# A change to a kernel

A Trainium2 kernel in Tile for eight cores. Each change is traced through the code before it is run; then its result is given, and at the end why.

## The inputs

From the reference program:

~~~python
kernel_name = 'mk_decoder_preln_d1_seqx_r4_672255'
~~~

The reference program's inputs, by name, type and shape, before any split over the cores:

~~~text
x: bfloat16 [32, 112, 256]
ctx_1024: bfloat16 [32, 375, 256]
L0_attn_W_qkv: bfloat16 [256, 768]
L0_attn_W_out: bfloat16 [256, 256]
L0_xattn_Wq: bfloat16 [256, 256]
L0_xattn_Wkv: bfloat16 [256, 512]
L0_xattn_Wo: bfloat16 [256, 256]
L0_xattn_rel_bias: bfloat16 [32, 16]
L0_ffn_router_w: bfloat16 [8, 256]
L0_ffn_gate_w: bfloat16 [8, 256, 512]
L0_ffn_gate_b: bfloat16 [8, 512]
L0_ffn_up_w: bfloat16 [8, 256, 512]
L0_ffn_up_b: bfloat16 [8, 512]
L0_ffn_down_w: bfloat16 [8, 512, 256]
L0_ffn_down_b: bfloat16 [8, 256]
~~~

## The kernel

This version passes the check below.

~~~python
import numpy as np
import ml_dtypes
import concourse.bass as bass
from concourse import mybir
BF = mybir.dt.bfloat16
F32 = mybir.dt.float32
AF = mybir.ActivationFunctionType
OP = mybir.AluOpType
AX = mybir.AxisListType
PSUM = bass.MemoryType.PSUM
B, S, D, KC, H = 4, 112, 256, 375, 16
T = B * S
CH = [(0, 128), (128, 128), (256, 119)]
RUNS = [[15, 0], [14, 21], [13, 48], [12, 66], [11, 80], [10, 89], [9, 96], [8, 100], [7, 104], [6, 105], [5, 106],
        [4, 107], [3, 108], [2, 109], [1, 110], [0, 111], [17, 112], [18, 113], [19, 114], [20, 115], [21, 116],
        [22, 117], [23, 118], [24, 119], [25, 123], [26, 127], [27, 134], [28, 143], [29, 157], [30, 175], [31, 202]]
NF = 512
NWARM = 8
MULC = (0, 1, 2)
ORDER = [8 * g + 2 * r + p for r in range(4) for g in range(2) for p in range(2)]
def input_shard_spec():
    sh = (("core_a", "core_b", "hbm"), None, None)
    return {"x": sh, "ctx_1024": sh}
def _table(parts):
    off, o = {}, 0
    for n, a in parts.items():
        off[n] = (o, a.shape[1])
        o += a.shape[1]
    return np.concatenate(list(parts.values()), 1).astype(ml_dtypes.bfloat16), off
def _consts():
    c = {}
    c["ident"] = np.eye(128, dtype=np.float32)
    j = np.zeros((128, 112), np.float32)
    j[np.arange(112), 111 - np.arange(112)] = 1
    c["rev"] = j
    k = np.arange(128)[:, None]
    q = np.arange(112)[None, :]
    c["cmask"] = np.where((k <= q) & (k > q - 64), 0.0, -1e30).astype(np.float32)
    d = {}
    oh = np.zeros((32, NF), np.float32)
    for n, (bk, i0) in enumerate(RUNS):
        i1 = RUNS[n + 1][1] if n + 1 < len(RUNS) else NF
        oh[bk, i0:i1] = 1
    d["oh"] = oh
    sel = np.zeros((32, 8 * 128), np.float32)
    for e in range(8):
        sel[e, e * 128:(e + 1) * 128] = 1
    d["sel"] = sel
    return _table(c), _table(d)
def kernel(tc, ins, outs):
    nc = tc.nc
    (cb_np, off), (db_np, off2) = _consts()
    cdram = nc.inline_tensor(cb_np, name="cbtab")
    ddram = nc.inline_tensor(db_np, name="dbtab")
    fscr = [nc.dram_tensor(f"fscr{i}", [H, NF], BF) for i in range(2)]
    x, ctx = ins["x"], ins["ctx_1024"]
    V, A, G, PE = nc.vector, nc.scalar, nc.gpsimd, nc.tensor
    with tc.tile_pool(name="per", bufs=1) as per, tc.tile_pool(name="wk", bufs=3) as wk:
        x_sb = per.tile([S, B, D], BF, name="x_sb")
        nc.sync.dma_start(out=x_sb[:], in_=x.rearrange("b s d -> s b d"))
        relb = per.tile([32, H], BF, name="relb")
        nc.scalar.dma_start(out=relb[:], in_=ins["L0_xattn_rel_bias"][:, :])
        cb2 = per.tile([32, db_np.shape[1]], BF, name="cb2")
        nc.scalar.dma_start(out=cb2[:], in_=ddram[:, :])
        cb = per.tile([128, cb_np.shape[1]], BF, name="cb")
        nc.scalar.dma_start(out=cb[:], in_=cdram[:, :])
        wqkv = per.tile([128, 2, 768], BF, name="wqkv")
        nc.sync.dma_start(out=wqkv[:], in_=ins["L0_attn_W_qkv"].rearrange("(k p) n -> p k n", p=128))
        A.preload_act_table_set("natural_log_exp_and_others")
        ctx_sb = per.tile([128, 12, D], BF, name="ctx_sb")
        cf = ctx.rearrange("b k d -> (b k) d")
        nc.sync.dma_start(out=ctx_sb[:, 0:4, :], in_=cf[0:512, :].rearrange("(c p) d -> p c d", p=128))
        wkv = per.tile([128, 2, 512], BF, name="wkv")
        nc.sync.dma_start(out=wkv[:], in_=ins["L0_xattn_Wkv"].rearrange("(k p) n -> p k n", p=128))
        w256 = {}
        for n in ["L0_xattn_Wq", "L0_attn_W_out", "L0_xattn_Wo"]:
            w256[n] = per.tile([128, 2, 256], BF, name=n)
            nc.sync.dma_start(out=w256[n][:], in_=ins[n].rearrange("(k p) n -> p k n", p=128))
        nc.sync.dma_start(out=ctx_sb[:, 4:8, :], in_=cf[512:1024, :].rearrange("(c p) d -> p c d", p=128))
        nc.sync.dma_start(out=ctx_sb[:, 8:11, :], in_=cf[1024:1408, :].rearrange("(c p) d -> p c d", p=128))
        nc.sync.dma_start(out=ctx_sb[:92, 11, :], in_=cf[1408:1500, :])
        rw = per.tile([8, D], BF, name="rw")
        nc.sync.dma_start(out=rw[:], in_=ins["L0_ffn_router_w"][:, :])
        gbr = per.tile([64, 128], BF, name="gbr")
        nc.sync.dma_start(out=gbr[:32, :], in_=ins["L0_ffn_gate_b"].rearrange("e (c p) -> (e c) p", p=128))
        nc.sync.dma_start(out=gbr[32:, :], in_=ins["L0_ffn_up_b"].rearrange("e (c p) -> (e c) p", p=128))
        db = per.tile([8, D], BF, name="db")
        nc.sync.dma_start(out=db[:], in_=ins["L0_ffn_down_b"][:, :])
        wg = per.tile([128, 8, 2, 512], BF, name="wg")
        wu = per.tile([128, 8, 2, 512], BF, name="wu")
        wd = per.tile([128, 8, 4, 256], BF, name="wd")
        def C(n, p=128):
            o, w = off[n]
            return cb[:p, o:o + w]
        def C2(n, p=32):
            o, w = off2[n]
            return cb2[:p, o:o + w]
        ident, rev, cm0 = C("ident"), C("rev", 112), C("cmask", S)
        warm = per.tile([128, 512], BF, name="warm")
        V.memset(warm[:], 0.0)
        eps = per.tile([128, 1], F32, name="eps")
        V.memset(eps[:], 1e-5)
        identf = per.tile([112, 112], F32, name="identf")
        va = per.tile([S, B, H, 17], BF, name="va")
        vx = per.tile([128, B, 3, H, 17], BF, name="vx")
        ctxT = per.tile([128, 2, 1536], BF, name="ctxT")
        kxT = per.tile([128, 2, 1536], BF, name="kxT")
        G.memset(va[:, :, :, 16:17], 1.0)
        G.memset(vx[:, :, :, :, 16:17], 1.0)
        G.memset(ctxT[:, :, 1500:], 0.0)
        NP = 5
        Pbuf = [per.tile([128, H * S + 16], BF, name=f"P{i}") for i in range(NP)]
        for p in Pbuf:
            G.memset(p[:, H * S:], 0.0)
        pcount = [0]
        EBm = per.tile([128, 3, H, S], BF, name="EBm")
        x2 = per.tile([S, B, D], F32, name="x2")
        x3 = per.tile([S, B, D], F32, name="x3")
        wqm = per.tile([128, 2, 2, 256], BF, name="wqm")
        wxm = per.tile([128, 2, 2, 256], BF, name="wxm")
        G.memset(wqm[:], 0.0)
        G.memset(wxm[:], 0.0)
        q2 = per.tile([128, 2, B, 2, S], BF, name="q2")
        kT = per.tile([128, 2, T], BF, name="kT")
        xnT = per.tile([128, 2, T], BF, name="xnT")
        xn3T = per.tile([128, 2, T], BF, name="xn3T")
        rwT = per.tile([128, 2, 8], F32, name="rwT")
        gub = per.tile([128, 64], F32, name="gub")
        gates = per.tile([S, B, 8], F32, name="gates")
        gT = per.tile([8, T + 16], BF, name="gT")
        G.memset(gT[:], 0.0)
        def newton_rsqrt(dst, var, tag, n):
            vv = wk.tile([S, n], F32, name="nv" + tag)
            t1 = wk.tile([S, n], F32, name="nt" + tag)
            I32 = mybir.dt.int32
            V.tensor_scalar(out=vv[:], in0=var, scalar1=1e-5, scalar2=None, op0=OP.add)
            V.tensor_scalar(out=t1[:].bitcast(I32), in0=vv[:].bitcast(I32), scalar1=1, scalar2=None, op0=OP.logical_shift_right)
            V.tensor_scalar(out=dst.bitcast(I32), in0=t1[:].bitcast(I32), scalar1=-1, scalar2=0x5F3759DF, op0=OP.mult, op1=OP.add)
            for _ in range(3):
                V.tensor_tensor(out=t1[:], in0=dst, in1=dst, op=OP.mult)
                V.scalar_tensor_tensor(out=t1[:], in0=t1[:], scalar=-0.5, in1=vv[:], op0=OP.mult, op1=OP.mult)
                V.scalar_tensor_tensor(out=dst, in0=t1[:], scalar=1.5, in1=dst, op0=OP.add, op1=OP.mult)
        E = mybir.EngineType
        from contextlib import ExitStack
        with ExitStack() as es:
            pM = es.enter_context(tc.tile_pool(name="pM", bufs=2, space=PSUM))
            pO = es.enter_context(tc.tile_pool(name="pO", bufs=2, space=PSUM))
            es2 = ExitStack()
            pS = es2.enter_context(tc.tile_pool(name="pS", bufs=2, space=PSUM))
            def misc(shape, dt):
                return pM.tile(shape, dt, name="misc")
            evi = [0]
            def evac(out, in_, eng=None):
                if eng is None:
                    eng = "AV"[evi[0] % 2]
                    evi[0] += 1
                (A.copy if eng == "A" else V.tensor_copy)(out=out, in_=in_)
            for i in range(2 * NWARM):
                wt = pS.tile([128, 2, 512], F32, name="Sp")
                wr = warm[:] if i < NWARM else x_sb[:, 0:2].rearrange("p b d -> p (b d)")
                PE.matmul(wt[:, 0, :], lhsT=wr[:, 0:128], rhs=wr, start=True, stop=True)
            relp = per.tile([32, 4, 2, 2], BF, name="relp")
            V.tensor_copy(out=relp[:], in_=relb[:].rearrange("b (g r p) -> b r g p", g=2, r=4, p=2))
            ft = misc([H, NF], F32)
            PE.matmul(ft[:], lhsT=relp[:].rearrange("b r g p -> b (r g p)"), rhs=C2("oh"), start=True, stop=True)
            fsb = per.tile([H, 2, NF], BF, name="fsb")
            A.copy(out=fsb[:, 0], in_=ft[:])
            A.activation(out=fsb[:, 1], in_=ft[:], func=AF.Exp)
            for i in range(2):
                nc.sync.dma_start(out=fscr[i][:, :], in_=fsb[:, i])
            for c, (o, n) in enumerate(CH):
                nc.sync.dma_start(out=EBm[:n, c], in_=bass.AP(tensor=fscr[int(c in MULC)], offset=o, ap=[[1, n], [NF, H], [1, S]]))
            for e in range(8):
                nc.sync.dma_start(out=wg[:, e], in_=ins["L0_ffn_gate_w"][e].rearrange("(k p) f -> p k f", p=128))
                nc.sync.dma_start(out=wu[:, e], in_=ins["L0_ffn_up_w"][e].rearrange("(k p) f -> p k f", p=128))
                nc.sync.dma_start(out=wd[:, e], in_=ins["L0_ffn_down_w"][e].rearrange("(k p) f -> p k f", p=128))
            st1 = per.tile([S, B, 6], F32, name="st1")
            mv1 = per.tile([S, B, 2], F32, name="mv1")
            rs1 = per.tile([S, B], F32, name="rs1")
            for b in range(B):
                V.bn_stats(out=st1[:, b], in_=x_sb[:, b])
            for b in range(B):
                V.bn_aggr(out=mv1[:, b], in_=st1[:, b])
            A.activation(out=rs1[:], in_=mv1[:, :, 1], func=AF.Ln, bias=eps[:S, :], scale=1.0)
            A.activation(out=rs1[:], in_=rs1[:], func=AF.Exp, scale=-0.5)
            for bb in range(2):
                tp = misc([128, 2, 2, S], BF)
                for i in range(2):
                    b = 2 * bb + i
                    xn = wk.tile([S, D], BF, name="xn")
                    V.tensor_scalar(out=xn[:], in0=x_sb[:, b], scalar1=mv1[:, b, 0:1], scalar2=rs1[:, b:b + 1], op0=OP.subtract, op1=OP.mult)
                    for k in range(2):
                        PE.transpose(tp[:, k, i, :], xn[:, 128 * k:128 * k + 128], ident[:S, :S])
                evac(xnT[:, :, 2 * bb * S:2 * (bb + 1) * S], tp[:].rearrange("p k i s -> p k (i s)"))
            for k in range(2):
                for par in range(2):
                    eng = V if k == 0 else G
                    eng.tensor_copy(out=wqm[:, par, k].rearrange("p (h j d) -> p h j d", j=2, d=16)[:, :, par],
                                    in_=wqkv[:, k, 0:256].rearrange("p (h j d) -> p h j d", j=2, d=16)[:, :, par])
                    G.tensor_copy(out=wxm[:, par, k].rearrange("p (h j d) -> p h j d", j=2, d=16)[:, :, par],
                                  in_=w256["L0_xattn_Wq"][:, k].rearrange("p (h j d) -> p h j d", j=2, d=16)[:, :, par])
            def qkv_q(g, par):
                ps = misc([128, 512], F32)
                for k in range(2):
                    PE.matmul(ps[:, :T], lhsT=wqm[:, par, k, 128 * g:128 * g + 128], rhs=xnT[:, k, :], start=k == 0, stop=k == 1)
                evac(q2[:, g, :, par, :], ps[:, :T].rearrange("p (b s) -> p b s", b=B))
            def qkv_k(g):
                ps = misc([128, 512], F32)
                for k in range(2):
                    PE.matmul(ps[:, :T], lhsT=wqkv[:, k, 256 + 128 * g:384 + 128 * g], rhs=xnT[:, k, :], start=k == 0, stop=k == 1)
                evac(kT[:, g, :], ps[:, :T])
            def qkv_v(bb):
                ps = misc([S, 2, D], F32)
                for i in range(2):
                    b = 2 * bb + i
                    for k in range(2):
                        PE.matmul(ps[:, i], lhsT=xnT[:, k, b * S:(b + 1) * S], rhs=wqkv[:, k, 512:], start=k == 0, stop=k == 1)
                evac(va[:, 2 * bb:2 * bb + 2, :, 0:16], ps[:].rearrange("p i (h d) -> p i h d", h=H))
            for g in range(2):
                for par in range(2):
                    qkv_q(g, par)
                qkv_k(g)
            def ctx_tr(i4):
                tp = misc([128, 2, 4, 128], BF)
                for j in range(4):
                    i = 4 * i4 + j
                    n = 128 if i < 11 else 92
                    for k in range(2):
                        PE.transpose(tp[:, k, j, :n], ctx_sb[:n, i, 128 * k:128 * k + 128], ident[:n, :n])
                w = 512 if i4 < 2 else 476
                evac(ctxT[:, :, 512 * i4:512 * i4 + w], tp[:].rearrange("p k j s -> p k (j s)")[:, :, :w], "V")
            def ctx_k(i, g):
                o = 512 * i
                ps = misc([128, 512], F32)
                for k in range(2):
                    PE.matmul(ps[:], lhsT=wkv[:, k, 128 * g:128 * g + 128], rhs=ctxT[:, k, o:o + 512], start=k == 0, stop=k == 1)
                evac(kxT[:, g, o:o + 512], ps[:], "A")
            vxf = vx[:].rearrange("p b c h d -> p (b c) h d")
            def ctx_v(j):
                ps = misc([128, 2, D], F32)
                for ii in range(2):
                    b, c = divmod(2 * j + ii, 3)
                    o = b * KC + CH[c][0]
                    for k in range(2):
                        PE.matmul(ps[:, ii], lhsT=ctxT[:, k, o:o + 128], rhs=wkv[:, k, 256:], start=k == 0, stop=k == 1)
                evac(vxf[:, 2 * j:2 * j + 2, :, 0:16], ps[:].rearrange("p i (h d) -> p i h d", h=H), "A")
            def ctx_gen():
                for i in range(3):
                    ctx_tr(i)
                    yield
                    for g in range(2):
                        ctx_k(i, g)
                        yield
                    for j in ((0,), (1, 2), (3, 4, 5))[i]:
                        ctx_v(j)
                        yield
            def bias_gen():
                V.tensor_copy(out=identf[:], in_=ident[:112, :112])
                tb = misc([128, 2, 8], BF)
                for k in range(2):
                    PE.transpose(tb[:, k, :], rw[:, 128 * k:128 * k + 128], ident[:8, :8])
                V.tensor_copy(out=rwT[:], in_=tb[:])
                yield
                tb = misc([128, 64], BF)
                PE.transpose(tb[:], gbr[:], ident[:64, :64])
                V.tensor_copy(out=gub[:], in_=tb[:])
                yield
            def transp(src, dst, perm, eng):
                tp = misc([128, 2, S], BF)
                for k in range(2):
                    PE.transpose(tp[:, k, :], src[:, 128 * k:128 * k + 128], perm)
                evac(dst, tp[:], eng)
            def normalise(O):
                On = wk.tile([S, D], BF, name="On")
                rc = wk.tile([S, H], F32, name="rc")
                V.reciprocal(out=rc[:], in_=O[:S, :, 16])
                V.tensor_tensor(out=On[:].rearrange("p (h d) -> p h d", h=H), in0=O[:S, :, 0:16],
                                in1=rc[:].unsqueeze(2).to_broadcast([S, H, 16]), op=OP.mult)
                return On
            def outproj(OT, w, res, dst):
                ps = misc([S, D], F32)
                for k in range(2):
                    PE.matmul(ps[:], lhsT=OT[:, k, :], rhs=w256[w][:, k, :], start=k == 0, stop=k == 1)
                V.tensor_tensor(out=dst, in0=ps[:], in1=res, op=OP.add)
            def stats(src, tag):
                st = wk.tile([S, 6], F32, name="st" + tag)
                mv = wk.tile([S, 2], F32, name="mv" + tag)
                V.bn_stats(out=st[:], in_=src)
                V.bn_aggr(out=mv[:], in_=st[:])
                return mv
            qxs = {}
            def chain_S(b, O):
                On = normalise(O)
                yield
                OT = wk.tile([128, 2, S], BF, name="OT")
                transp(On, OT[:], ident[:S, :S], "V")
                yield
                outproj(OT, "L0_attn_W_out", x_sb[:, b], x2[:, b])
                mv = stats(x2[:, b], "2")
                rs = wk.tile([S, 1], F32, name="rs2")
                A.activation(out=rs[:], in_=mv[:, 1:2], func=AF.Ln, bias=eps[:S, :], scale=1.0)
                A.activation(out=rs[:], in_=rs[:], func=AF.Exp, scale=-0.5)
                yield
                xn = wk.tile([S, D], BF, name="xn")
                V.tensor_scalar(out=xn[:], in0=x2[:, b], scalar1=mv[:, 0:1], scalar2=rs[:, 0:1], op0=OP.subtract, op1=OP.mult)
                yield
                xnT2 = wk.tile([128, 2, S], BF, name="xnT2")
                transp(xn, xnT2[:], rev, "V")
                yield
                qx = per.tile([128, 2, 2, S], BF, name=f"qx{b}")
                ps = misc([128, 2, 2, S], F32)
                for g in range(2):
                    for par in range(2):
                        for k in range(2):
                            PE.matmul(ps[:, g, par], lhsT=wxm[:, par, k, 128 * g:128 * g + 128], rhs=xnT2[:, k, :], start=k == 0, stop=k == 1)
                evac(qx[:], ps[:], "V")
                qxs[b] = qx
                yield
            def chain_X(b, O):
                On = normalise(O)
                yield
                OT = wk.tile([128, 2, S], BF, name="OT")
                transp(On, OT[:], rev, "V")
                yield
                outproj(OT, "L0_xattn_Wo", x2[:, b], x3[:, b])
                mv = stats(x3[:, b], "3")
                yield
                rs = wk.tile([S, 1], F32, name="rs3")
                if b < 2:
                    A.activation(out=rs[:], in_=mv[:, 1:2], func=AF.Ln, bias=eps[:S, :], scale=1.0)
                    A.activation(out=rs[:], in_=rs[:], func=AF.Exp, scale=-0.5)
                else:
                    newton_rsqrt(rs[:], mv[:, 1:2], "3", 1)
                xf = wk.tile([S, D], F32, name="xf")
                V.tensor_scalar(out=xf[:], in0=x3[:, b], scalar1=mv[:, 0:1], scalar2=rs[:, 0:1], op0=OP.subtract, op1=OP.mult)
                yield
                tp = misc([128, 2, S], F32)
                for k in range(2):
                    PE.transpose(tp[:, k, :], xf[:, 128 * k:128 * k + 128], identf[:])
                xfT = wk.tile([128, 2, S], F32, name="xfT")
                evac(xfT[:], tp[:], "A")
                G.tensor_copy(out=xn3T[:, :, b * S:(b + 1) * S], in_=xfT[:])
                yield
                lg = misc([S, 8], F32)
                for k in range(2):
                    PE.matmul(lg[:], lhsT=xfT[:, k, :], rhs=rwT[:, k, :], start=k == 0, stop=k == 1)
                m8 = wk.tile([S, 8], F32, name="m8")
                V.max(out=m8[:], in_=lg[:])
                lgs = wk.tile([S, 8], F32, name="lgs")
                V.tensor_scalar(out=lgs[:], in0=lg[:], scalar1=m8[:, 0:1], scalar2=None, op0=OP.subtract)
                mk = wk.tile([S, 8], F32, name="mk")
                V.tensor_scalar(out=mk[:], in0=lg[:], scalar1=m8[:, 1:2], scalar2=None, op0=OP.is_ge)
                ex = wk.tile([S, 8], F32, name="ex")
                zs = wk.tile([S, 1], F32, name="zs")
                if b < 2:
                    A.activation(out=ex[:], in_=lgs[:], func=AF.Exp, accum_out=zs[:])
                    yield
                else:
                    th = wk.tile([S, 8], F32, name="th")
                    dn = wk.tile([S, 8], F32, name="dn")
                    A.activation(out=th[:], in_=lgs[:], func=AF.Tanh, scale=0.5)
                    yield
                    V.tensor_scalar(out=dn[:], in0=th[:], scalar1=-1.0, scalar2=1.0, op0=OP.mult, op1=OP.add)
                    V.reciprocal(out=dn[:], in_=dn[:])
                    V.scalar_tensor_tensor(out=ex[:], in0=th[:], scalar=1.0, in1=dn[:], op0=OP.add, op1=OP.mult)
                    V.tensor_reduce(out=zs[:], in_=ex[:], axis=AX.X, op=OP.add)
                em = wk.tile([S, 8], F32, name="em")
                V.tensor_tensor(out=em[:], in0=mk[:], in1=ex[:], op=OP.mult)
                sm = wk.tile([S, 1], F32, name="sm")
                V.tensor_reduce(out=sm[:], in_=em[:], axis=AX.X, op=OP.add)
                V.scalar_tensor_tensor(out=sm[:], in0=zs[:], scalar=1e-9, in1=sm[:], op0=OP.mult, op1=OP.add)
                V.reciprocal(out=sm[:], in_=sm[:])
                V.tensor_scalar(out=gates[:, b], in0=em[:], scalar1=sm[:, 0:1], scalar2=None, op0=OP.mult)
                yield
                gp = misc([8, S], F32)
                PE.transpose(gp[:], gates[:, b], identf[:])
                V.tensor_copy(out=gT[:, b * S:(b + 1) * S], in_=gp[:])
                yield
            units = [("S", b, 0) for b in range(B)] + [("X", b, c) for b in range(B) for c in range(3)]
            Ps, Os, Sps = {}, {}, {}
            def score(hs):
                kind, b, c = units[hs // 2]
                t = hs % 2
                Sp = pS.tile([128, 2, 512], F32, name="Sp")
                Sps[hs] = Sp
                n = S if kind == "S" else CH[c][1]
                addb = kind == "S" or c not in MULC
                if addb:
                    for rr in range(2):
                        bb = cm0.unsqueeze(1).to_broadcast([S, 4, S]) if kind == "S" else EBm[:n, c, 8 * t + 4 * rr:8 * t + 4 * rr + 4]
                        PE.matmul(Sp[:, rr, :448].rearrange("p (h s) -> p h s", h=4), lhsT=ident[:n, :], rhs=bb, start=True, stop=False, skip_group_check=True)
                for g in range(2):
                    for rr in range(2):
                        r = 2 * t + rr
                        if kind == "S":
                            kk = kT[32 * r:32 * r + 32, g, b * S:(b + 1) * S]
                            qq = q2[32 * r:32 * r + 32, g, b]
                        else:
                            o = b * KC + CH[c][0]
                            kk = kxT[32 * r:32 * r + 32, g, o:o + n]
                            qq = qxs[b][32 * r:32 * r + 32, g]
                        PE.matmul(Sp[:n, rr, 224 * g:224 * g + 224], lhsT=kk, rhs=qq.rearrange("p j s -> p (j s)"),
                                  start=not addb, stop=True, skip_group_check=True)
            def expo(hs):
                kind, b, c = units[hs // 2]
                t = hs % 2
                n = S if kind == "S" else CH[c][1]
                if t == 0:
                    Ps[hs // 2] = Pbuf[pcount[0] % NP]
                    pcount[0] += 1
                P = Ps[hs // 2]
                A.activation(out=P[:n, t * 896:(t + 1) * 896].rearrange("p (a c) -> p a c", a=2),
                             in_=Sps[hs][:n, :, :448], func=AF.Exp, scale=0.25 if kind == "S" else 1.0)
            def mult(hs):
                kind, b, c = units[hs // 2]
                if kind == "S" or c not in MULC:
                    return
                t = hs % 2
                n = CH[c][1]
                P = Ps[hs // 2]
                V.tensor_tensor(out=P[:n, t * 896:(t + 1) * 896].rearrange("p (h s) -> p h s", h=8),
                                                       in0=P[:n, t * 896:(t + 1) * 896].rearrange("p (h s) -> p h s", h=8),
                                                       in1=EBm[:n, c, 8 * t:8 * t + 8], op=OP.mult)
            avn = {}
            def av(hs):
                kind, b, c = units[hs // 2]
                t = hs % 2
                key = (kind, b)
                if key not in Os:
                    Os[key] = pO.tile([128, H, 17], F32, name="O")
                    avn[key] = 0
                tot = 2 if kind == "S" else 6
                O, P = Os[key], Ps[hs // 2]
                n = S if kind == "S" else CH[c][1]
                for pos in range(8 * t, 8 * t + 8):
                    h = ORDER[pos]
                    vv = va[:, b, h, :] if kind == "S" else vx[:n, b, c, h, :]
                    PE.matmul(O[:, h, :], lhsT=P[:n, pos * S:pos * S + 128], rhs=vv, start=avn[key] == 0 and pos == 8 * t,
                              stop=avn[key] == tot - 1, skip_group_check=True)
                avn[key] += 1
                if avn[key] == tot:
                    chains.append(chain_S(b, O) if kind == "S" else chain_X(b, O))
                    owner[id(chains[-1])] = key
            chains, owner = [], {}
            done = set()
            def advance(lst, k=99):
                for gen in list(lst)[:k]:
                    try:
                        next(gen)
                    except StopIteration:
                        lst.remove(gen)
                        done.add(owner.get(id(gen)))
            bg = [bias_gen()]
            qkv_v(0)
            cx = [ctx_gen()]
            vdone = [False]
            pend_mult, pend_av = [], []
            NH = 2 * len(units)
            score(0)
            hs = 0
            step = 0
            scored = 1
            while hs < NH or pend_av or pend_mult:
                assert step < 200
                advance(chains)
                while scored <= hs + 1 and scored < NH:
                    kind, b, c = units[scored // 2]
                    if not (kind == "S" or ("S", b) in done):
                        break
                    score(scored)
                    scored += 1
                did = None
                if hs < scored and hs < NH:
                    expo(hs)
                    did = hs
                    hs += 1
                for h2 in pend_mult:
                    mult(h2)
                    k2 = units[h2 // 2]
                    pend_av.append((step + 1, h2))
                pend_mult = [did] if did is not None else []
                for it in [p for p in pend_av if p[0] <= step]:
                    pend_av.remove(it)
                    av(it[1])
                if step == 0:
                    qkv_v(1)
                else:
                    advance(cx, 1)
                    advance(bg, 1)
                step += 1
            xchains = list(chains)
            es2.close()
            pG = es.enter_context(tc.tile_pool(name="pG", bufs=4, space=PSUM))
            def moe_group(b0, nb, side):
                t0, n = b0 * S, nb * S
                pbs = wk.tile([128, 8, 224], BF, name="pbs")
                for e in range(8):
                    pb = misc([128, 512], F32)
                    PE.matmul(pb[:, :n], lhsT=C2("sel", 8)[:, e * 128:(e + 1) * 128], rhs=gT[:, t0:t0 + n], start=True, stop=True)
                    evac(pbs[:, e, :n], pb[:, :n])
                Y = pO.tile([128, nb, D], F32, name="O")
                for i in range(nb):
                    PE.matmul(Y[:, i, :], lhsT=gT[:, (b0 + i) * S:(b0 + i) * S + 128], rhs=db[:], start=i == 0, stop=False, skip_group_check=True)
                hbuf = {}
                def down(e):
                    h = hbuf.pop(e)
                    for i in range(nb):
                        for f in range(4):
                            PE.matmul(Y[:, i, :], lhsT=h[:, f, i * S:i * S + 128], rhs=wd[:, e, f, :], start=False,
                                      stop=e == 7 and f == 3, skip_group_check=True)
                for e in range(8):
                    h = wk.tile([128, 4, 224 + 16], BF, name="h", bufs=3)
                    sl = wk.tile([128, 4, n], BF, name="sl")
                    G.memset(h[:, :, n:n + 16], 0.0)
                    for f in range(4):
                        gu = pG.tile([128, 2, 256], F32, name="gu")
                        for j, w in enumerate((wg, wu)):
                            for k in range(2):
                                PE.matmul(gu[:, j, :n], lhsT=w[:, e, k, 128 * f:128 * f + 128], rhs=xn3T[:, k, t0:t0 + n],
                                          start=k == 0, stop=k == 1)
                        A.activation(out=sl[:, f, :], in_=gu[:, 0, :n], func=AF.Silu, bias=gub[:, 4 * e + f:4 * e + f + 1])
                        V.scalar_tensor_tensor(out=h[:, f, :n], in0=gu[:, 1, :n], scalar=gub[:, 32 + 4 * e + f:33 + 4 * e + f],
                                               in1=sl[:, f, :], op0=OP.add, op1=OP.mult)
                        if f % 2 == 0:
                            continue
                        advance(side)
                    V.tensor_tensor(out=h[:, :, :n], in0=h[:, :, :n], in1=pbs[:, e, :n].unsqueeze(1).to_broadcast([128, 4, n]), op=OP.mult)
                    hbuf[e] = h
                    if e:
                        down(e - 1)
                down(7)
                y_sb = per.tile([S, nb, D], BF, name=f"y{b0}")
                V.tensor_tensor(out=y_sb[:], in0=Y[:S], in1=x3[:, b0:b0 + nb], op=OP.add)
                send(b0, nb, y_sb)
            o = outs[0].rearrange("(r b) s d -> s r b d", r=8)
            def send(b0, nb, y_sb):
                every = per.tile([S, 8, nb * D], BF, name=f"every{b0}")
                with tc.collective(replica_groups=[list(range(8))], shared_outs=[every[:]], sems=1) as cc:
                    (recv,) = cc.sems
                    cc.remote_dma_broadcast_einops(every[:], y_sb[:].rearrange("p b d -> p (b d)"), remote_sem=recv, repeat="R p f -> S p R f")
                    cc.wait_inc(recv, 16, acquire=[every[:]])
                if nb == 2:
                    for r in range(8):
                        nc.sync.dma_start(out=o[:, r, b0:b0 + nb, :], in_=every[:, r].rearrange("p (b d) -> p b d", b=nb))
                else:
                    for q in range(2):
                        nc.sync.dma_start(out=o[:, 4 * q:4 * q + 4, b0, :], in_=every[:, 4 * q:4 * q + 4])
            while not (("X", 0) in done and ("X", 1) in done):
                advance(xchains)
            moe_group(0, 2, xchains)
            while xchains:
                advance(xchains)
            moe_group(2, 2, [])
~~~

## The check

Each version is built for the chip and then run in the instruction-level simulator with its race detector on. The run must end, and the outputs must be finite and agree with the reference within bounds. A version can fail by a data race, a semaphore race, a deadlock, NaN or inf, wrong values, a read of memory that it has not written, or a refusal by the build. The simulator fills memory that was never written with NaN and refuses most reads of bytes that still belong to an earlier tile. Tile gives a tile its slot at its first write; tiles of one tag take their slots in the order in which the code first writes them, while other ready work may be reordered; a deadlock over slots is found when the kernel is built.

## Change 1, to the kernel above

~~~diff
--- before.py
+++ after.py
@@ -16,8 +16,10 @@
         [22, 117], [23, 118], [24, 119], [25, 123], [26, 127], [27, 134], [28, 143], [29, 157], [30, 175], [31, 202]]
 NF = 512
 NWARM = 8
+RC_LO, RC_HI = 1e-25, 1e-20
 MULC = (0, 1, 2)
 ORDER = [8 * g + 2 * r + p for r in range(4) for g in range(2) for p in range(2)]
+POS = {h: i for i, h in enumerate(ORDER)}
 def input_shard_spec():
     sh = (("core_a", "core_b", "hbm"), None, None)
     return {"x": sh, "ctx_1024": sh}
@@ -98,6 +100,12 @@
         ident, rev, cm0 = C("ident"), C("rev", 112), C("cmask", S)
         warm = per.tile([128, 512], BF, name="warm")
         V.memset(warm[:], 0.0)
+        rcall = per.tile([S, 8, H], F32, name="rcall")
+        ones = per.tile([S, S], BF, name="ones")
+        G.memset(ones[:], 1.0)
+        ysb = {0: per.tile([S, 2 * D + 16], BF, name="y0"), 2: per.tile([S, 2 * D], BF, name="y2")}
+        every = {0: per.tile([S, 8, 2 * D + 16], BF, name="every0"), 2: per.tile([S, 8, 2 * D], BF, name="every2")}
+        G.memset(ysb[0][:, 2 * D:], 0.0)
         eps = per.tile([128, 1], F32, name="eps")
         V.memset(eps[:], 1e-5)
         identf = per.tile([112, 112], F32, name="identf")
@@ -270,12 +278,12 @@
                 for k in range(2):
                     PE.transpose(tp[:, k, :], src[:, 128 * k:128 * k + 128], perm)
                 evac(dst, tp[:], eng)
-            def normalise(O):
+            def normalise(O, idx):
                 On = wk.tile([S, D], BF, name="On")
-                rc = wk.tile([S, H], F32, name="rc")
-                V.reciprocal(out=rc[:], in_=O[:S, :, 16])
+                rc = rcall[:, idx]
+                V.reciprocal(out=rc, in_=O[:S, :, 16])
                 V.tensor_tensor(out=On[:].rearrange("p (h d) -> p h d", h=H), in0=O[:S, :, 0:16],
-                                in1=rc[:].unsqueeze(2).to_broadcast([S, H, 16]), op=OP.mult)
+                                in1=rc.unsqueeze(2).to_broadcast([S, H, 16]), op=OP.mult)
                 return On
             def outproj(OT, w, res, dst):
                 ps = misc([S, D], F32)
@@ -288,9 +296,9 @@
                 V.bn_stats(out=st[:], in_=src)
                 V.bn_aggr(out=mv[:], in_=st[:])
                 return mv
-            qxs = {}
-            def chain_S(b, O):
-                On = normalise(O)
+            qxs = [per.tile([128, 2, 2, S], BF, name=f"qx{b}") for b in range(B)]
+            def chain_S(b, O, On=None):
+                On = On or normalise(O, b)
                 yield
                 OT = wk.tile([128, 2, S], BF, name="OT")
                 transp(On, OT[:], ident[:S, :S], "V")
@@ -307,17 +315,15 @@
                 xnT2 = wk.tile([128, 2, S], BF, name="xnT2")
                 transp(xn, xnT2[:], rev, "V")
                 yield
-                qx = per.tile([128, 2, 2, S], BF, name=f"qx{b}")
                 ps = misc([128, 2, 2, S], F32)
                 for g in range(2):
                     for par in range(2):
                         for k in range(2):
                             PE.matmul(ps[:, g, par], lhsT=wxm[:, par, k, 128 * g:128 * g + 128], rhs=xnT2[:, k, :], start=k == 0, stop=k == 1)
-                evac(qx[:], ps[:], "V")
-                qxs[b] = qx
-                yield
-            def chain_X(b, O):
-                On = normalise(O)
+                evac(qxs[b][:], ps[:], "V")
+                yield
+            def chain_X(b, O, On=None):
+                On = On or normalise(O, 4 + b)
                 yield
                 OT = wk.tile([128, 2, S], BF, name="OT")
                 transp(On, OT[:], rev, "V")
@@ -529,25 +535,98 @@
                     if e:
                         down(e - 1)
                 down(7)
-                y_sb = per.tile([S, nb, D], BF, name=f"y{b0}")
-                V.tensor_tensor(out=y_sb[:], in0=Y[:S], in1=x3[:, b0:b0 + nb], op=OP.add)
-                send(b0, nb, y_sb)
+                V.tensor_tensor(out=ysb[b0][:, 0:nb * D].rearrange("p (b d) -> p b d", b=nb), in0=Y[:S], in1=x3[:, b0:b0 + nb], op=OP.add)
+                if fast[0] and b0 == 0:
+                    while side:
+                        advance(side)
+                    flag()
+                send(b0, nb)
+            def flag():
+                ok = wk.tile([S, 8, H], F32, name="ok")
+                okr = wk.tile([S, 1], F32, name="okr")
+                okb = wk.tile([S, 1], BF, name="okb")
+                V.tensor_scalar(out=ok[:], in0=rcall[:], scalar1=RC_LO, scalar2=None, op0=OP.is_ge)
+                V.scalar_tensor_tensor(out=ok[:], in0=rcall[:], scalar=RC_HI, in1=ok[:], op0=OP.is_le, op1=OP.mult)
+                V.tensor_reduce(out=okr[:], in_=ok[:], axis=AX.XY, op=OP.min)
+                V.tensor_copy(out=okb[:], in_=okr[:])
+                rk = wk.tile([32, H], F32, name="rk")
+                rkr = wk.tile([32, 1], F32, name="rkr")
+                rkb = wk.tile([32, 1], BF, name="rkb")
+                V.tensor_scalar(out=rk[:], in0=relb[:], scalar1=-20.0, scalar2=None, op0=OP.is_ge)
+                V.scalar_tensor_tensor(out=rk[:], in0=relb[:], scalar=20.0, in1=rk[:], op0=OP.is_le, op1=OP.mult)
+                V.tensor_reduce(out=rkr[:], in_=rk[:], axis=AX.X, op=OP.min)
+                V.tensor_copy(out=rkb[:], in_=rkr[:])
+                ps = misc([S, 1], F32)
+                PE.matmul(ps[:], lhsT=ones[:], rhs=okb[:], start=True, stop=False)
+                PE.matmul(ps[:], lhsT=ones[:32, :], rhs=rkb[:], start=False, stop=True)
+                V.tensor_scalar(out=ysb[0][:, 2 * D:2 * D + 1], in0=ps[:], scalar1=S + 32 - 0.5, scalar2=None, op0=OP.is_lt)
             o = outs[0].rearrange("(r b) s d -> s r b d", r=8)
-            def send(b0, nb, y_sb):
-                every = per.tile([S, 8, nb * D], BF, name=f"every{b0}")
-                with tc.collective(replica_groups=[list(range(8))], shared_outs=[every[:]], sems=1) as cc:
+            def send(b0, nb):
+                ev, y_sb = every[b0], ysb[b0]
+                with tc.collective(replica_groups=[list(range(8))], shared_outs=[ev[:]], sems=1) as cc:
                     (recv,) = cc.sems
-                    cc.remote_dma_broadcast_einops(every[:], y_sb[:].rearrange("p b d -> p (b d)"), remote_sem=recv, repeat="R p f -> S p R f")
-                    cc.wait_inc(recv, 16, acquire=[every[:]])
-                if nb == 2:
-                    for r in range(8):
-                        nc.sync.dma_start(out=o[:, r, b0:b0 + nb, :], in_=every[:, r].rearrange("p (b d) -> p b d", b=nb))
-                else:
-                    for q in range(2):
-                        nc.sync.dma_start(out=o[:, 4 * q:4 * q + 4, b0, :], in_=every[:, 4 * q:4 * q + 4])
+                    cc.remote_dma_broadcast_einops(ev[:], y_sb[:], remote_sem=recv, repeat="R p f -> S p R f")
+                    cc.wait_inc(recv, 16, acquire=[ev[:]])
+                for r in range(8):
+                    nc.sync.dma_start(out=o[:, r, b0:b0 + nb, :], in_=ev[:, r, 0:nb * D].rearrange("p (b d) -> p b d", b=nb))
+            def moe_pass(side):
+                moe_group(0, 2, side)
+                while side:
+                    advance(side)
+                moe_group(2, 2, [])
             while not (("X", 0) in done and ("X", 1) in done):
                 advance(xchains)
-            moe_group(0, 2, xchains)
-            while xchains:
-                advance(xchains)
-            moe_group(2, 2, [])
+            fast = [True]
+            moe_pass(xchains)
+            fast[0] = False
+            fl = per.tile([1, 1], F32, name="fl")
+            fli = per.tile([1, 1], mybir.dt.int32, name="fli")
+            V.tensor_reduce(out=fl[:], in_=every[0][0:1, :, 2 * D:2 * D + 1], axis=AX.XY, op=OP.max)
+            V.tensor_copy(out=fli[:], in_=fl[:])
+            bad = nc.values_load(fli[0:1, 0:1], min_val=0, max_val=1,
+                                 skip_runtime_bounds_check_because="a maximum of 0/1 flags; selects a branch only")
+        with tc.If(bad > 0), tc.tile_pool(name="sf", bufs=1) as sf, ExitStack() as es:
+            pM = es.enter_context(tc.tile_pool(name="pM2", bufs=2, space=PSUM))
+            pO = es.enter_context(tc.tile_pool(name="pO2", bufs=2, space=PSUM))
+            pG = es.enter_context(tc.tile_pool(name="pG2", bufs=4, space=PSUM))
+            BQ = sf.tile([S, H, KC], BF, name="BQ")
+            nc.sync.dma_start(out=BQ[:], in_=bass.AP(tensor=fscr[0], offset=0, ap=[[1, S], [NF, H], [1, KC]]))
+            def safe_attn(kind, b):
+                O = pO.tile([128, H, 17], F32, name="O")
+                On = wk.tile([S, D], BF, name="On")
+                sm = wk.tile([S, H], F32, name="sfsm")
+                scale, n = (0.25, S) if kind == "S" else (1.0, KC)
+                chunks = [(0, S)] if kind == "S" else CH
+                for h in range(H):
+                    g, r, p = h // 8, (h % 8) // 2, h % 2
+                    rows = slice(32 * r, 32 * r + 32)
+                    ps = misc([S, 512], F32)
+                    if kind == "S":
+                        PE.matmul(ps[:, :n], lhsT=cm0, rhs=ident[:S, :S], start=True, stop=False, skip_group_check=True)
+                        PE.matmul(ps[:, :n], lhsT=q2[rows, g, b, p, :], rhs=kT[rows, g, b * S:b * S + n], start=False, stop=True, skip_group_check=True)
+                    else:
+                        PE.matmul(ps[:, :n], lhsT=ident[:S, :S], rhs=BQ[:, POS[h], :], start=True, stop=False, skip_group_check=True)
+                        PE.matmul(ps[:, :n], lhsT=qxs[b][rows, g, p, :], rhs=kxT[rows, g, b * KC:b * KC + n], start=False, stop=True, skip_group_check=True)
+                    mx = wk.tile([S, 1], F32, name="sfmx")
+                    V.tensor_reduce(out=mx[:], in_=ps[:, :n], axis=AX.X, op=OP.max)
+                    V.tensor_scalar(out=mx[:], in0=mx[:], scalar1=-scale, scalar2=None, op0=OP.mult)
+                    Pq = sf.tile([S, KC], BF, name="Pq")
+                    A.activation(out=Pq[:, :n], in_=ps[:, :n], func=AF.Exp, scale=scale, bias=mx[:, 0:1], accum_out=sm[:, h:h + 1])
+                    for ci, (o0, w) in enumerate(chunks):
+                        tp = misc([128, S], BF)
+                        PE.transpose(tp[:w, :], Pq[:, o0:o0 + w], ident[:S, :S])
+                        PT = wk.tile([128, S], BF, name="sfPT")
+                        V.tensor_copy(out=PT[:w, :], in_=tp[:w, :])
+                        vv = va[:, b, h, 0:16] if kind == "S" else vx[:w, b, ci, h, 0:16]
+                        PE.matmul(O[:S, h, 0:16], lhsT=PT[:w, :], rhs=vv, start=h == 0 and ci == 0, stop=ci == len(chunks) - 1, skip_group_check=True)
+                rc = wk.tile([S, H], F32, name="sfrc")
+                V.reciprocal(out=rc[:], in_=sm[:])
+                V.tensor_tensor(out=On[:].rearrange("p (h d) -> p h d", h=H), in0=O[:S, :, 0:16],
+                                in1=rc[:].unsqueeze(2).to_broadcast([S, H, 16]), op=OP.mult)
+                return On
+            for b in range(B):
+                for _ in chain_S(b, None, safe_attn("S", b)):
+                    pass
+                for _ in chain_X(b, None, safe_attn("X", b)):
+                    pass
+            moe_pass([])
~~~

### Trace

1. The hunks in order.
 - Constants: `RC_LO, RC_HI = 1e-25, 1e-20` and `POS`, the inverse of `ORDER`.
 - `per` tiles: `rcall` [112,8,16] F32, `ones` [112,112], `ysb` and `every` moved up. The `0` entries widen by 16 columns, and a memset fills that pad of `ysb[0]`.
 - `normalise` keeps its reciprocals in `rcall[:, idx]`.
 - `qxs` becomes a list made early. The chains accept a ready `On`.
 - `moe_group` writes `ysb[b0]`, drains `side`, and calls `flag()` before the first send.
 - `flag`: new `wk` tags, one `misc` bank, two matmuls.
 - `send` uses the persistent tiles and one output DMA per rank.
 - `values_load` reads the flag. `tc.If` holds PSUM pools `pM2`, `pO2`, `pG2`, SBUF pool `sf`, `safe_attn`, the chains again and `moe_pass([])`.

2. `rcall`: are all eight planes written before `flag` reads them? `chain_S` writes 0..3 and `chain_X` writes 4..7, each at its first `next`. `while side: advance(side)` stands before `flag()`, so X,2 and X,3 have run to their ends. All 128 columns are written. Closed by that loop.

3. Which branch is taken? The sum behind `O[:S, :, 16]` adds at most a few hundred exponentials of moderate scores. Its reciprocal is around 1e-3 to 1, far above 1e-20. So `op0=OP.is_le` with `RC_HI` gives 0, `okr` is 0, and `ps` is at most 32, from the `rkb` matmul. `is_lt` 143.5 then gives 1. The flag is 1 in ordinary cases, so the guarded path runs and its values must be right.

4. Flag arithmetic: `ones` [112,112] with `okb` [112,1] accumulates with `ones[:32]` and `rkb` [32,1]. The first has start=True, the second adds in the same bank, and TensorE writes PSUM in issue order. The result is on all 112 partitions, and VectorE writes it to column 512 of SBUF. Columns 513..527 come from `G.memset(ysb[0][:, 2 * D:], 0.0)`, so the broadcast reads only written bytes. VectorE has one PSUM input there, which is legal.

5. Can cores diverge at the `If`? Each core reduces `every[0][0:1, :, 512:513]`, the same eight gathered flags, by max. The value is 0 or 1 and equal on all eight, so the collectives inside are entered by all or by none.

6. PSUM in the branch: the first ExitStack ends before `tc.If`, so its 2+2+4 banks are returned, and the new pools take 2+2+4 = 8. `misc`, `moe_group` and `safe_attn` read `pM`, `pO`, `pG` as enclosing names, rebound before the first call. All old chains were exhausted. Does `safe_attn` exhaust two `misc` slots? `ps` is last read by the Exp activation, before the first `tp` needs more than the other slot; three `tp` chunks rotate, each freed by its copy to `PT`. `Pq` has one slot, freed after the last transpose of a head. No cycle.

7. Self-attention layout. For h=0: g=0, r=0, p=0. For h=7: g=0, r=3, p=1. For h=15: g=1, r=3, p=1. These match `8 * g + 2 * r + p`. `lhsT=cm0, rhs=ident` gives mask[key, query] with query on partitions. The second matmul adds q·k at rows 32r on both operands. The mask is inside the max, the scale 0.25 is applied to both score and bias, and each query has its diagonal unmasked, so the sum is at least about 1. No inf follows.

8. Cross-attention layout. `EBm` used offset o with element k+s; `BQ` uses offset 0 with s+k, k up to 374, so the greatest index is 111+374 = 485 < 512. `fscr[0]` holds the raw bias, written from `fsb[:, 0]`. Its rows are in r,g,p order, which `POS[h]` supplies: h=15 gives 15, h=8 gives 2. Queries are reversed in `qxs` by `rev`, and `chain_X` reverses again through `transp(On, OT[:], rev, "V")`. Scale is 1.0 as in the fast path.

9. Accumulation in `O`: start only at h=0, ci=0. By the Trainium skill's PSUM page that clears the bits of the bank over the quadrants written, and later heads overwrite where their bits are clear. For h=0, chunks 1 and 2 add; for h=1, chunk 0 overwrites columns 17..32 and chunks 1, 2 add. Heads use disjoint columns. Only `O[:S, :, 0:16]` is read, all written. Sums come from `accum_out=sm[:, h:h+1]` for every h, so `reciprocal` reads 16 written columns.

10. Operands: transpose output [w,112] bf16 has an even count; w is 112 in self-attention and 128, 128, 119 in cross-attention. `vx[:w, b, ci, h, 0:16]` was filled for all 128 rows by `ctx_v`. `mx` is a [112,1] fp32 pointer bias in SBUF. GpSimd touches no PSUM. Legal.

11. Second pass over shared state: `x2`, `x3`, `gT`, `xn3T` and `qxs` are rewritten in data order, X after S for each b. Tile tracks these. The output rows are written twice by `nc.sync`; the same queue does not order their completion, but the DRAM accesses are tracked, so Tile waits. `every[0]` is written again by peers: is a slow core still reading it? `shared_outs=[ev[:]]` names the buffer whose local reads must precede the exchange. The inside of `tc.collective` is not printed.

12. Space is the open question. `per` before was about 168,788 bytes: 49,152 expert weights, 18,080 `Pbuf`, 10,752 `EBm`, 16,384 `every`, and the rest. `wk` was 11,512 × 3 = 34,536. The sum is 203,324.
 After: `per` grows by 512+224+32+256+8 to 169,820. `wk` grows by 944−64 per slot set to 37,176. `sf` adds 12,000+750. The total is 219,746 before padding.

13. The Trainium skill's SBUF page gives 224 KiB active, 229,376 bytes, and about 208 KiB, 212,992, once 16 KiB of SWDGE descriptor scratch is set aside. The total lies under the first and 6,754 over the second. Every plain DMA in this kernel comes from `nc.sync` or `nc.scalar`, which need no such ring, but what the remote broadcast uses and whether the builder reserves it regardless is not printed. The space question does not close by the code; it is the leading way to fail.

14. `On = On or normalise(O, b)`: if a tile object were false, `normalise(None, b)` would raise. Nothing printed gives a tile a false value.

15. Weighing: the forced branch computes the same attention in a max-subtracted form, with layouts, bias rows, written bits and slots all agreeing. The riskiest new access is the second exchange into `every[0]`, closed as far as printed by `shared_outs` and `cc.wait_inc(recv, 16, acquire=[ev[:]])`. The remaining doubt is SBUF space against the reserved scratch. A pass is forecast with limited confidence, with a build refusal next.

Verdict before the run: it passes the check (chance of passing: 54 in 100).

### Result

The version was refused by the build.

~~~text
ValueError: Not enough space for pool "sf" with 12.46875 kb per partition, max_allocated=0 in MemoryType.SB. There was 4.5 kb per partition left
Pool allocated at kernel.py:644
~~~

## Trying a fix

Steps 12 and 13 found this fault: pool "sf" wants 12.46875 kb, 12,000 bytes of `BQ` plus padded `Pq`, and 4.5 kb is left. Only `BQ` is large; each head reads one of its 16 rows, so the repair loads one row at a time.

~~~diff
--- before.py
+++ after.py
@@ -590,6 +590,4 @@
             pO = es.enter_context(tc.tile_pool(name="pO2", bufs=2, space=PSUM))
             pG = es.enter_context(tc.tile_pool(name="pG2", bufs=4, space=PSUM))
-            BQ = sf.tile([S, H, KC], BF, name="BQ")
-            nc.sync.dma_start(out=BQ[:], in_=bass.AP(tensor=fscr[0], offset=0, ap=[[1, S], [NF, H], [1, KC]]))
             def safe_attn(kind, b):
                 O = pO.tile([128, H, 17], F32, name="O")
@@ -606,5 +604,7 @@
                         PE.matmul(ps[:, :n], lhsT=q2[rows, g, b, p, :], rhs=kT[rows, g, b * S:b * S + n], start=False, stop=True, skip_group_check=True)
                     else:
-                        PE.matmul(ps[:, :n], lhsT=ident[:S, :S], rhs=BQ[:, POS[h], :], start=True, stop=False, skip_group_check=True)
+                        BQ = sf.tile([S, KC], BF, name="BQ")
+                        nc.sync.dma_start(out=BQ[:], in_=bass.AP(tensor=fscr[0], offset=POS[h] * NF, ap=[[1, S], [1, KC]]))
+                        PE.matmul(ps[:, :n], lhsT=ident[:S, :S], rhs=BQ[:], start=True, stop=False, skip_group_check=True)
                         PE.matmul(ps[:, :n], lhsT=qxs[b][rows, g, p, :], rhs=kxT[rows, g, b * KC:b * KC + n], start=False, stop=True, skip_group_check=True)
                     mx = wk.tile([S, 1], F32, name="sfmx")
~~~

`BQ` and `Pq` now take 768 padded bytes each, 1.5 kb against the 4.5 kb left. The greatest offset is 15·512 + 485, inside `fscr[0]`. The single `BQ` slot is freed by its head's bias matmul, which depends on nothing later, so no cycle arises. The remaining risk lies in what the refusal hid: the guarded branch has not yet run, with its reused `wk` slots and second exchange into `every`. A pass is more likely than not. Chance of passing: 66 in 100.

The patched version passed the check.

The run confirms that `sf` now fits and that the version passes the check; it was not run on a chip. The patch cures the fault for the check. It gives up the single load of `BQ`: the branch now makes 64 loads, and with one slot each waits for the previous head's bias matmul. Four of the five `Pbuf` tiles, idle in the branch, could instead hold the 16 rows at four rows each.

## Why change 1 failed

The deciding limit is the Trainium skill's SBUF page: roughly 208 KiB of the 224 are usable on trn2 once the descriptor scratch is reserved. `per` and `wk` are still open at the `If`, because only the PSUM stack ended, so their bytes stay held beside `sf`. Before the change those two pools were the only SBUF ones, and their sum of about 203,324 bytes stayed below the limit.

On a chip. The build refuses this version, so no program exists and nothing reaches a chip.

The trace in hindsight. Step 13 went wrong, and step 15 followed it. The bytes in step 12 were right before padding, and step 13 found their sum over the usable limit. It then treated the 16 KiB scratch as perhaps not reserved, because plain DMAs come from `nc.sync` or `nc.scalar`. The SBUF page, which the step itself cited, subtracts the reserve in the size accounting for trn2. A total over that limit was a refusal, yet step 15 ranked it below a pass.

Step 12 also left out padding. Rounding each tile up to 32 bytes adds about 1,228 bytes in `per` and `wk` and 18 in `sf`, all in the same direction. By this count 4,768 bytes are left, where the message reports 4.5 kb, 4,608 bytes; 160 bytes stay unaccounted for, and either figure is below the 12,000 of `BQ` alone. Without the reserve the count would leave 21,152 bytes, enough for `sf`, so the message bears the reserve out. The patched version's pass agrees with the forecast that nothing else in the change fails the check, but it tests the other steps only together.

To carry over. When a change opens or enlarges an SBUF pool while the large pools are still held, add for every tag its largest tile, padded to 32 bytes and multiplied by its `bufs`, and compare with the roughly 208 KiB usable on trn2, whichever engine issues the DMAs.
